# A change to a kernel

A Trainium2 kernel in raw Bass. Each change is traced through the code before it is run; then its result is given, and at the end why.

## The inputs

From the reference program:

~~~python
kernel_name = 'mk_conv_seq_d1_conv_nchw256_r4_248427'
_drawn_inputs = setup_inputs
def setup_inputs(seed: int=0):
    np.random.seed(seed)
    _w = jnp.asarray
    def _rec_inputs():
        import jax
        import jax.numpy as jnp
        _gk = jax.random.key(seed)
        x = 7.22e-05 + 1 * jax.random.normal(jax.random.fold_in(_gk, 1), (8, 64, 16, 16), jnp.float32)
        return x
    x = _rec_inputs()
    def _L0_conv_setup():
        import jax, jax.numpy as jnp
        import numpy as np
        EPS = 1e-05
        GROUPS = 32
        def group_norm(x, w, b):
            B, C, H, W = x.shape
            g = GROUPS
            xr = x.reshape(B, g, C // g, H * W)
            mean = xr.mean(axis=(2, 3), keepdims=True)
            var = xr.var(axis=(2, 3), keepdims=True)
            h = ((xr - mean) / jnp.sqrt(var + EPS)).reshape(B, C, H, W)
            return h * w[None, :, None, None] + b[None, :, None, None]
        key = jax.random.key(seed)
        ks = jax.random.split(key, 7)
        B, C, H, W = (8, 64, 16, 16)
        d = C // 8
        x = jax.random.normal(ks[0], (B, C, H, W), dtype=jnp.float32)
        norm_w = 1.0 + 0.1 * jax.random.normal(ks[1], (C,), dtype=jnp.float32)
        norm_b = 0.1 * jax.random.normal(ks[2], (C,), dtype=jnp.float32)
        s = 1.0 / np.sqrt(C)
        Wq = jax.random.normal(ks[3], (d, C), dtype=jnp.float32) * s
        Wk = jax.random.normal(ks[4], (d, C), dtype=jnp.float32) * s
        Wv = jax.random.normal(ks[5], (C, C), dtype=jnp.float32) * s
        Wproj = jax.random.normal(ks[6], (C, C), dtype=jnp.float32) * s
        gamma = jnp.full((1,), 0.5, dtype=jnp.float32)
        return {'x': x, 'norm_w': norm_w, 'norm_b': norm_b, 'Wq': Wq, 'Wk': Wk, 'Wv': Wv, 'Wproj': Wproj, 'gamma': gamma}
    _L0_conv_all = _L0_conv_setup()
    _L0_conv_in = {k: v for k, v in _L0_conv_all.items() if k in ('norm_w', 'norm_b', 'Wq', 'Wk', 'Wv', 'Wproj', 'gamma')}
    del _L0_conv_all
    return {'x': x, 'L0_conv_norm_w': _L0_conv_in['norm_w'], 'L0_conv_norm_b': _L0_conv_in['norm_b'], 'L0_conv_Wq': _L0_conv_in['Wq'], 'L0_conv_Wk': _L0_conv_in['Wk'], 'L0_conv_Wv': _L0_conv_in['Wv'], 'L0_conv_Wproj': _L0_conv_in['Wproj'], 'L0_conv_gamma': _L0_conv_in['gamma']}
def setup_inputs(seed=0):
    import zlib
    import numpy as np
    out = dict(_drawn_inputs(seed))
    spreads = {}
    factors = {'L0_conv_norm_w': 2.878}
    for name, (base, spread) in spreads.items():
        noise = np.random.default_rng([zlib.crc32(name.encode()), seed]).standard_normal(out[name].shape)
        drawn = base * np.exp(spread * noise) if base else spread * noise
        out[name] = jnp.asarray(drawn.astype(out[name].dtype))
    for name, factor in factors.items():
        out[name] = (out[name] * factor).astype(out[name].dtype)
    return out
~~~

## The kernel

This version passes the check below.

~~~python
from contextlib import ExitStack
import concourse.bass as bass
from concourse import mybir
ALU = mybir.AluOpType
ACT = mybir.ActivationFunctionType
AX_X = mybir.AxisListType.X
F32 = mybir.dt.float32
F32R = mybir.dt.float32r
BF16 = mybir.dt.bfloat16
B, C, HH, WW = 8, 64, 16, 16
N = HH * WW
GROUPS = 32
CPG = C // GROUPS
D = C // 8
EPS = 1e-5
SCALE = float(D) ** -0.5
P = 128
PAIRS = B // 2
QUADS = B // 4
UW = 2 * C
PARTS = 4
ROWS = PARTS * D
NH = N // P
NORM_W, NORM_B, GAMMA, QMASK, KMASK = range(5)
WQ = KMASK + 1
WK = WQ + 2 * ROWS
WV = WK + 2 * ROWS
WPROJ = WV + P
PACK_COLS = WPROJ + P
WARM = (3840, 512, 1536, 1024, 1024, 1024)
def build_attention(nc, x, pack, out):
    x_pairs = x.rearrange("(j s) c n -> j (s c) n", s=2)
    out_pairs = out.rearrange("(j s) c n -> j (s c) n", s=2)
    with ExitStack() as ctx:
        def sb(name, shape, dt=F32):
            return ctx.enter_context(nc.sbuf_tensor(name, shape, dt))
        def bank(name):
            return ctx.enter_context(nc.psum_tensor(name, [P, 512], F32))
        def sem(name):
            return ctx.enter_context(nc.semaphore(name))
        X = sb("X", [P, PAIRS, N])
        par = sb("par", [P, PACK_COLS])
        zeros = sb("zeros", [P, 512], BF16)
        neg_half_g = sb("neg_half_g", [P, P])
        ident = sb("ident", [P, P])
        ident_r = sb("ident_r", [P, P], F32R)
        neg_ones = sb("neg_ones", [P, P], F32R)
        exponent = sb("exponent", [P, 2])
        warm_exp = sb("warm_exp", [P, 1])
        stats = sb("stats", [P, PAIRS, 6])
        mv = sb("mv", [P, PAIRS, 2])
        dev = sb("dev", [P, PAIRS])
        dev2 = sb("dev2", [P, PAIRS])
        var = sb("var", [P, PAIRS])
        negm_w = sb("negm_w", [P, PAIRS])
        rstd = sb("rstd", [P, PAIRS])
        mul = sb("mul", [P, PAIRS])
        add = sb("add", [P, PAIRS])
        H = sb("H", [P, PAIRS, N])
        WU = sb("WU", [P, P])
        QKhi = sb("QKhi", [P, QUADS, 2 * N], F32R)
        Qs = sb("Qs", [P, QUADS, N], F32R)
        Ks = sb("Ks", [P, QUADS, N], F32R)
        U = sb("U", [P, PAIRS, NH, 2, UW])
        mx = sb("mx", [P, PAIRS, 2, NH])
        MXC = sb("MXC", [P, PAIRS, NH, P], F32R)
        MXT = sb("MXT", [P, PAIRS, N], F32R)
        E = sb("E", [P, B, NH, N])
        rec = sb("rec", [P, PAIRS, NH * 2])
        Z = sb("Z", [P, PAIRS, NH, 2, C])
        Y = sb("Y", [P, PAIRS, N])
        bank_qk = [bank("qk0"), bank("qk1")]
        bank_m = bank("bank_m")
        bank_u = bank("bank_u")
        bank_st = [bank("st0"), bank("st1")]
        bank_s = [bank("s0"), bank("s1")]
        bank_gn = bank_st
        bank_pv = [bank_qk[0], bank_u]
        bank_t = bank_qk[1]
        x_in = [sem(f"x_in{j}") for j in range(PAIRS)]
        par_in = sem("par_in")
        zeros_set, mxc_zeroed, neg_g_set, ident_set = sem("zeros_set"), sem("mxc_zeroed"), sem("neg_g_set"), sem("ident_set")
        exponent_set, identr_set = sem("exponent_set"), sem("identr_set")
        ones_set, pool_chain = sem("ones_set"), sem("pool_chain")
        stats_done, mv_done, group_stats = sem("stats_done"), sem("mv_done"), sem("group_stats")
        dev_done, dev2_done, var_done, negm_w_done = sem("dev_done"), sem("dev2_done"), sem("var_done"), sem("negm_w_done")
        rstd_done, mul_done, add_done = sem("rstd_done"), sem("mul_done"), sem("add_done")
        h_dve, h_act = sem("h_dve"), sem("h_act")
        wu_ready, wu_kept = sem("wu_ready"), sem("wu_kept")
        qk_ready, qk_high, qk_stacked = sem("qk_ready"), sem("qk_high"), sem("qk_stacked")
        u_ready, u_kept = sem("u_ready"), sem("u_kept")
        s_ready, max_done, max_high, max_cols = sem("s_ready"), sem("max_done"), sem("max_high"), sem("max_cols")
        max_turned, max_rows = sem("max_turned"), sem("max_rows")
        st_ready, exp_done = sem("st_ready"), sem("exp_done")
        pv_ready, rec_done, z_done, turned = sem("pv_ready"), sem("rec_done"), sem("z_done"), sem("turned")
        y_done, y_out = sem("y_done"), sem("y_out")
        block = ctx.enter_context(nc.Block())
        @block.sync
        def _(sp):
            for j in (0, 2):
                sp.dma_start(X[:, j, :], x_pairs[j]).then_inc(x_in[j], 16)
            for j in range(PAIRS):
                sp.wait_ge(y_done, j + 1)
                sp.dma_start(out_pairs[j], Y[:, j, :]).then_inc(y_out, 16)
            sp.wait_ge(y_out, 16 * PAIRS)
        @block.gpsimd
        def _(pool):
            nc.gpsimd.memset(ident[:], 0.0).then_inc(pool_chain, 1)
            nc.gpsimd.memset(neg_half_g[:], -1.0 / CPG).then_inc(pool_chain, 1)
            pool.wait_ge(pool_chain, 1)
            nc.gpsimd.affine_select(out=ident[:], in_=ident[:], compare_op=ALU.not_equal, fill=1.0, base=0,
                                    pattern=[[-1, P]], channel_multiplier=1).then_inc(ident_set, 1)
            blocks = neg_half_g[:].rearrange("p (g c) -> p g c", c=CPG)
            pool.wait_ge(pool_chain, 2)
            nc.gpsimd.affine_select(out=blocks, in_=blocks, compare_op=ALU.is_ge, fill=0.0, base=0,
                                    pattern=[[-CPG, P // CPG], [0, CPG]], channel_multiplier=1).then_inc(pool_chain, 1)
            pool.wait_ge(pool_chain, 3)
            nc.gpsimd.affine_select(out=blocks, in_=blocks, compare_op=ALU.is_ge, fill=0.0, base=CPG - 1,
                                    pattern=[[CPG, P // CPG], [0, CPG]], channel_multiplier=-1).then_inc(neg_g_set, 1)
            nc.gpsimd.memset(exponent[:], -0.5).then_inc(exponent_set, 1)
            nc.gpsimd.memset(neg_ones[:].bitcast(F32), -1.0).then_inc(ones_set, 1)
            nc.gpsimd.memset(MXC[:].rearrange("p j h c -> p (j h c)").bitcast(F32), 0.0).then_inc(mxc_zeroed, 1)
            nc.gpsimd.memset(U[:].rearrange("p j h s c -> p (j h s) c")[:, :, C:UW], 1.0).then_inc(ones_set, 1)
            pool.wait_ge(exponent_set, 1)
            for q in range(QUADS):
                two = slice(2 * q, 2 * q + 2)
                pool.wait_ge(var_done, q + 1)
                nc.gpsimd.tensor_tensor(rstd[:, two], var[:, two], exponent[:], ALU.pow).then_inc(rstd_done, 1)
        @block.scalar
        def _(act):
            for j in (1, 3):
                act.dma_start(X[:, j, :], x_pairs[j]).then_inc(x_in[j], 16)
            act.dma_start(par[:], pack).then_inc(par_in, 16)
            act.wait_ge(zeros_set, 1)
            nc.scalar.activation(warm_exp[:], zeros[:, 0:1], ACT.Exp)
            def keep_high(q):
                act.wait_ge(qk_ready, q + 1)
                for t in range(2):
                    cols = slice(t * N, (t + 1) * N)
                    nc.scalar.copy(QKhi[:, q, cols], bank_qk[q][:, cols]).then_inc(qk_high, 1)
            def norm_odd(q):
                j = 2 * q + 1
                act.wait_ge(add_done, 2 * (q + 1))
                act.wait_ge(x_in[j], 16)
                nc.scalar.activation(H[:, j, :], X[:, j, :], ACT.Identity, bias=add[:, j:j + 1],
                                     scale=mul[:, j:j + 1]).then_inc(h_act, 1)
            def keep_u(q):
                act.wait_ge(u_ready, q + 1)
                nc.scalar.copy(U[:, 2 * q:2 * q + 2, :, :, 0:C].rearrange("p j h s c -> p (j h s) c"),
                               bank_u[:].rearrange("p (g c) -> p g c", c=C)).then_inc(u_kept, 1)
            def keep_max_rows(p):
                act.wait_ge(max_turned, p + 1)
                half = (p % 2) * N
                nc.scalar.copy(MXT[:, p, :], bank_m[:, half:half + N]).then_inc(max_rows, 1)
            def exps(b):
                act.wait_ge(st_ready, b + 1)
                nc.scalar.activation(E[:, b, :, :].rearrange("p h n -> p (h n)"), bank_st[b % 2][:], ACT.Exp,
                                     scale=SCALE).then_inc(exp_done, 1)
            def keep_wu():
                act.wait_ge(wu_ready, 1)
                nc.scalar.activation(WU[:], bank_m[:, 0:P], ACT.Copy,
                                     scale=par[:, GAMMA:GAMMA + 1]).then_inc(wu_kept, 1)
            act.wait_ge(ident_set, 1)
            nc.scalar.copy(ident_r[:], ident[:]).then_inc(identr_set, 1)
            norm_odd(0)
            keep_wu()
            norm_odd(1)
            keep_high(0)
            keep_u(0)
            keep_high(1)
            keep_u(1)
            for p in range(PAIRS):
                keep_max_rows(p)
                exps(2 * p)
                exps(2 * p + 1)
        @block.vector
        def _(dve):
            nc.vector.memset(zeros[:], 0.0).then_inc(zeros_set, 1)
            def channel_stats(q):
                for j in (2 * q, 2 * q + 1):
                    dve.wait_ge(x_in[j], 16)
                    nc.vector.bn_stats(stats[:, j, :], X[:, j, :]).then_inc(stats_done, 1)
                for j in (2 * q, 2 * q + 1):
                    dve.wait_ge(stats_done, j + 1)
                    nc.vector.bn_aggr(mv[:, j, :], stats[:, j, :]).then_inc(mv_done, 1)
            def group_var(q):
                two = slice(2 * q, 2 * q + 2)
                dve.wait_ge(group_stats, q + 1)
                neg = bank_gn[q][:, 0:4].rearrange("p (j t) -> p t j", t=2)
                nc.vector.tensor_tensor(dev[:, two], neg[:, 0, :], mv[:, two, 0], ALU.add).then_inc(dev_done, 1)
                dve.wait_ge(dev_done, q + 1)
                nc.vector.tensor_tensor(dev2[:, two], dev[:, two], dev[:, two], ALU.mult).then_inc(dev2_done, 1)
                dve.wait_ge(dev2_done, q + 1)
                nc.vector.scalar_tensor_tensor(out=var[:, two], in0=dev2[:, two], scalar=EPS, in1=neg[:, 1, :],
                                               op0=ALU.add, op1=ALU.subtract).then_inc(var_done, 1)
                if q == 0:
                    dve.wait_ge(par_in, 16)
                nc.vector.tensor_scalar(negm_w[:, two], neg[:, 0, :], par[:, NORM_W:NORM_W + 1], None,
                                        ALU.mult).then_inc(negm_w_done, 1)
            def affine(q):
                j = 2 * q
                dve.wait_ge(rstd_done, q + 1)
                nc.vector.tensor_scalar(mul[:, j:j + 2], rstd[:, j:j + 2], par[:, NORM_W:NORM_W + 1], None,
                                        ALU.mult).then_inc(mul_done, 1)
                dve.wait_ge(negm_w_done, q + 1)
                for i in range(2):
                    nc.vector.tensor_scalar(add[:, j + i:j + i + 1], negm_w[:, j + i:j + i + 1],
                                            rstd[:, j + i:j + i + 1], par[:, NORM_B:NORM_B + 1], ALU.mult,
                                            ALU.add).then_inc(add_done, 1)
                dve.wait_ge(mul_done, q + 1)
                dve.wait_ge(add_done, 2 * q + 1)
                nc.vector.tensor_scalar(H[:, j, :], X[:, j, :], mul[:, j:j + 1], add[:, j:j + 1], ALU.mult,
                                        ALU.add).then_inc(h_dve, 1)
            def stack(q):
                for t, (dst, mask) in enumerate(((Qs, QMASK), (Ks, KMASK))):
                    dve.wait_ge(qk_high, 2 * q + 2)
                    cols = slice(t * N, (t + 1) * N)
                    nc.vector.scalar_tensor_tensor(out=dst[:, q, :], in0=QKhi[:, q, cols].bitcast(F32),
                                                   scalar=par[:, mask:mask + 1], in1=bank_qk[q][:, cols],
                                                   op0=ALU.mult, op1=ALU.add).then_inc(qk_stacked, 1)
            def row_max(b):
                dve.wait_ge(s_ready, b + 1)
                nc.vector.tensor_reduce(mx[:, b // 2, b % 2, :], bank_s[b % 2][:].rearrange("p (h m) -> p h m", h=NH),
                                        AX_X, ALU.max).then_inc(max_done, 1)
            def split_max(p):
                r = 2 * ROWS * (p % 2)
                high = MXC[:, p, :, r:r + ROWS + 1:ROWS].rearrange("p h s -> p s h")
                low = MXC[:, p, :, r + 1:r + ROWS + 2:ROWS].rearrange("p h s -> p s h")
                if p == 0:
                    dve.wait_ge(mxc_zeroed, 1)
                dve.wait_ge(max_done, 2 * p + 2)
                nc.vector.tensor_copy(high, mx[:, p, :, :]).then_inc(max_high, 1)
                dve.wait_ge(max_high, p + 1)
                nc.vector.tensor_tensor(low, mx[:, p, :, :], high.bitcast(F32), ALU.subtract).then_inc(max_cols, 1)
            def normalize(p):
                dve.wait_ge(pv_ready, p + 1)
                pv = bank_pv[p % 2][:].rearrange("p (g c) -> p g c", c=P)
                nc.vector.reciprocal(rec[:, p, :].unsqueeze(2), pv[:, :, C:C + 1]).then_inc(rec_done, 1)
                dve.wait_ge(rec_done, p + 1)
                nc.vector.tensor_tensor(Z[:, p, :, :, :].rearrange("p h s c -> p (h s) c"), pv[:, :, 0:C],
                                        rec[:, p, :].unsqueeze(2).to_broadcast([P, NH * 2, C]),
                                        ALU.mult).then_inc(z_done, 1)
            def residual(p):
                dve.wait_ge(turned, p + 1)
                half = (p % 2) * N
                nc.vector.tensor_tensor(Y[:, p, :], bank_t[:, half:half + N], X[:, p, :], ALU.add).then_inc(y_done, 1)
            channel_stats(0)
            channel_stats(1)
            group_var(0)
            group_var(1)
            affine(0)
            affine(1)
            stack(0)
            row_max(0)
            row_max(1)
            split_max(0)
            stack(1)
            for p in range(1, PAIRS):
                row_max(2 * p)
                row_max(2 * p + 1)
                split_max(p)
                if p == PAIRS - 1:
                    normalize(0)
            for p in range(PAIRS):
                if p > 0:
                    normalize(p)
                residual(p)
        @block.tensor
        def _(pe):
            pe.wait_ge(zeros_set, 1)
            def keep_warm(stage, bank):
                left = WARM[stage]
                while left > 0:
                    n = min(left, 512)
                    nc.tensor.matmul(bank[:, 0:n], zeros[:, 0:P], zeros[:, 0:n], start=True, stop=True)
                    left -= n
            def weights_u():
                pe.wait_ge(par_in, 16)
                nc.tensor.matmul(bank_m[:, 0:P], par[:, WV:WV + P], par[:, WPROJ:WPROJ + P], start=True,
                                 stop=True).then_inc(wu_ready, 1)
            def group_stats_of(q):
                if q == 0:
                    pe.wait_ge(neg_g_set, 1)
                pe.wait_ge(mv_done, 2 * q + 2)
                nc.tensor.matmul(bank_gn[q][:, 0:4], neg_half_g[:],
                                 mv[:, 2 * q:2 * q + 2, :].rearrange("p j t -> p (j t)"), start=True,
                                 stop=True).then_inc(group_stats, 1)
            def project_qk(q):
                if q == 0:
                    pe.wait_ge(par_in, 16)
                pe.wait_ge(h_dve, q + 1)
                pe.wait_ge(h_act, q + 1)
                for t, w in enumerate((WQ, WK)):
                    for i, j in enumerate((2 * q, 2 * q + 1)):
                        mm = nc.tensor.matmul(bank_qk[q][2 * ROWS * i:2 * ROWS * (i + 1), t * N:(t + 1) * N],
                                              par[:, w:w + 2 * ROWS], H[:, j, :], start=True, stop=True)
                mm.then_inc(qk_ready, 1)
            def project_u(q):
                if q == 0:
                    pe.wait_ge(wu_kept, 1)
                else:
                    pe.wait_ge(u_kept, q)
                for i, j in enumerate((2 * q, 2 * q + 1)):
                    for h in range(NH):
                        k = (i * NH + h) * P
                        mm = nc.tensor.matmul(bank_u[:, k:k + P], H[:, j, h * P:(h + 1) * P], WU[:], start=True,
                                              stop=True)
                mm.then_inc(u_ready, 1)
            def scores_by_query(p):
                if p % 2 == 0:
                    pe.wait_ge(qk_stacked, p + 2)
                if p >= 1:
                    pe.wait_ge(max_done, 2 * p)
                for h in range(NH):
                    for b in (2 * p, 2 * p + 1):
                        r = ROWS * (b % 4)
                        mm = nc.tensor.matmul(bank_s[b % 2][:, h * N:(h + 1) * N],
                                              Qs[r:r + ROWS, b // 4, h * P:(h + 1) * P], Ks[r:r + ROWS, b // 4, :],
                                              start=True, stop=True)
                        if h == NH - 1:
                            mm.then_inc(s_ready, 1)
            def turn_max(p):
                if p == 0:
                    pe.wait_ge(identr_set, 1)
                else:
                    pe.wait_ge(max_rows, p)
                pe.wait_ge(max_cols, p + 1)
                half = (p % 2) * N
                for h in range(NH):
                    mm = nc.tensor.matmul(bank_m[:, half + h * P:half + (h + 1) * P], MXC[:, p, h, :], ident_r[:],
                                          start=True, stop=True)
                mm.then_inc(max_turned, 1)
            def scores_by_key(p):
                if p >= 1:
                    pe.wait_ge(exp_done, 2 * p)
                for h in range(NH):
                    for b in (2 * p, 2 * p + 1):
                        r = ROWS * (b % 4)
                        nc.tensor.matmul(bank_st[b % 2][:, h * N:(h + 1) * N], Ks[r:r + ROWS, b // 4, h * P:(h + 1) * P],
                                         Qs[r:r + ROWS, b // 4, :], start=(h == 0), stop=False, skip_group_check=True)
                if p == 0:
                    pe.wait_ge(ones_set, 1)
                pe.wait_ge(max_rows, p + 1)
                for h in range(NH):
                    for b in (2 * p, 2 * p + 1):
                        r = ROWS * (b % 4)
                        mm = nc.tensor.matmul(bank_st[b % 2][:, h * N:(h + 1) * N], neg_ones[r:r + 2, :],
                                              MXT[r:r + 2, p, :], start=False, stop=(h == NH - 1),
                                              skip_group_check=True)
                        if h == NH - 1:
                            mm.then_inc(st_ready, 1)
            def weigh_values(p, s):
                if p == 0:
                    pe.wait_ge(ones_set, 2)
                if p % 2 == 0:
                    pe.wait_ge(u_kept, p // 2 + 1)
                if p >= 2:
                    pe.wait_ge(z_done, p - 1)
                b = 2 * p + s
                pe.wait_ge(exp_done, b + 1)
                for h in range(NH):
                    k = (2 * h + s) * P
                    for m in range(NH):
                        mm = nc.tensor.matmul(bank_pv[p % 2][:, k:k + UW], E[:, b, m, h * P:(h + 1) * P],
                                              U[:, p, m, s, :], start=(m == 0), stop=(m == NH - 1))
                if s == 1:
                    mm.then_inc(pv_ready, 1)
            def turn_output(p):
                pe.wait_ge(z_done, p + 1)
                if p >= 1:
                    pe.wait_ge(y_done, p)
                half = (p % 2) * N
                for h in range(NH):
                    mm = nc.tensor.transpose(bank_t[:, half + h * P:half + (h + 1) * P],
                                             Z[:, p, h, :, :].rearrange("p s c -> p (s c)"), ident[:])
                mm.then_inc(turned, 1)
            keep_warm(0, bank_s[0])
            group_stats_of(0)
            keep_warm(1, bank_s[0])
            group_stats_of(1)
            keep_warm(2, bank_s[0])
            weights_u()
            project_qk(0)
            project_u(0)
            project_qk(1)
            scores_by_query(0)
            project_u(1)
            keep_warm(3, bank_qk[0])
            scores_by_query(1)
            turn_max(0)
            keep_warm(4, bank_qk[0])
            scores_by_key(0)
            turn_max(1)
            keep_warm(5, bank_qk[0])
            scores_by_query(2)
            for p in range(PAIRS):
                weigh_values(p, 0)
                if p + 1 < PAIRS:
                    scores_by_key(p + 1)
                if p >= 1:
                    turn_output(p - 1)
                weigh_values(p, 1)
                if p + 3 < PAIRS:
                    scores_by_query(p + 3)
                if p + 2 < PAIRS:
                    turn_max(p + 2)
            turn_output(PAIRS - 1)
def pack_parameters(norm_w, norm_b, Wq, Wk, Wv, Wproj, gamma, np):
    pack = np.zeros((P, PACK_COLS), np.float32)
    part = (np.arange(P) % ROWS) // D
    pack[:, QMASK] = np.where(part >= 2, -1.0, 0.0)
    pack[:, KMASK] = np.where(part % 2 == 1, -1.0, 0.0)
    for s in range(2):
        rows = slice(s * C, (s + 1) * C)
        pack[rows, NORM_W], pack[rows, NORM_B] = norm_w, norm_b
        for part in range(PARTS):
            k = s * ROWS + part * D
            pack[rows, WQ + k:WQ + k + D] = Wq.T
            pack[rows, WK + k:WK + k + D] = Wk.T
        pack[rows, WV + s * C:WV + (s + 1) * C] = Wv
        pack[rows, WPROJ + s * C:WPROJ + (s + 1) * C] = Wproj.T
    pack[:, GAMMA] = gamma[0]
    return pack
def kernel(x, L0_conv_norm_w, L0_conv_norm_b, L0_conv_Wq, L0_conv_Wk, L0_conv_Wv, L0_conv_Wproj, L0_conv_gamma):
    import numpy as np
    import concourse.bacc as bacc
    from concourse.bass_utils import run_bass_kernel_spmd
    x = np.ascontiguousarray(x).reshape(B, C, N)
    pack = pack_parameters(*(np.asarray(v) for v in (L0_conv_norm_w, L0_conv_norm_b, L0_conv_Wq, L0_conv_Wk,
                                                      L0_conv_Wv, L0_conv_Wproj, L0_conv_gamma)), np)
    nc = bacc.Bacc("TRN2", target_bir_lowering=False, num_devices=1)
    arrays = {"x_dram": x, "pack_dram": pack}
    args = [nc.dram_tensor(name, v.shape, F32, kind="ExternalInput").ap() for name, v in arrays.items()]
    out = nc.dram_tensor("out_dram", (B, C, N), F32, kind="ExternalOutput").ap()
    build_attention(nc, *args, out)
    got = run_bass_kernel_spmd(nc, [arrays], core_ids=[0])
    return got.results[0]["out_dram"].reshape(B, C, HH, WW)
~~~

## The check

Each version is built for the chip and then run in the instruction-level simulator with its race detector on. The run must end, and the outputs must be finite and agree with the reference within bounds. A version can fail by a data race, a semaphore race, a deadlock, NaN or inf, wrong values, a read of memory that it has not written, or a refusal by the build. The simulator fills memory that was never written with NaN and refuses most reads of bytes that still belong to an earlier tile.

## Change 1, to the kernel above

~~~diff
--- before.py
+++ after.py
@@ -27,7 +27,7 @@
 WV = WK + 2 * ROWS
 WPROJ = WV + P
 PACK_COLS = WPROJ + P
-WARM = (3840, 512, 1536, 1024, 1024, 1024)
+WARM = (3968, 640, 1536, 512, 1024)
 def build_attention(nc, x, pack, out):
     x_pairs = x.rearrange("(j s) c n -> j (s c) n", s=2)
     out_pairs = out.rearrange("(j s) c n -> j (s c) n", s=2)
@@ -66,17 +66,18 @@
         MXC = sb("MXC", [P, PAIRS, NH, P], F32R)
         MXT = sb("MXT", [P, PAIRS, N], F32R)
         E = sb("E", [P, B, NH, N])
-        rec = sb("rec", [P, PAIRS, NH * 2])
+        rec = sb("rec", [P, PAIRS * NH, 2])
         Z = sb("Z", [P, PAIRS, NH, 2, C])
         Y = sb("Y", [P, PAIRS, N])
-        bank_qk = [bank("qk0"), bank("qk1")]
+        bank_q, bank_k = bank("bank_q"), bank("bank_k")
         bank_m = bank("bank_m")
         bank_u = bank("bank_u")
         bank_st = [bank("st0"), bank("st1")]
         bank_s = [bank("s0"), bank("s1")]
         bank_gn = bank_st
-        bank_pv = [bank_qk[0], bank_u]
-        bank_t = bank_qk[1]
+        last = PAIRS - 1
+        bank_pv = {(p, h): (bank_q, bank_u)[p % 2] if (p, h) != (last, 1) else bank_s[0] for p in range(PAIRS) for h in range(NH)}
+        bank_t = {(p, h): bank_k if (p, h) != (last, 1) else bank_s[1] for p in range(PAIRS) for h in range(NH)}
         x_in = [sem(f"x_in{j}") for j in range(PAIRS)]
         par_in = sem("par_in")
         zeros_set, mxc_zeroed, neg_g_set, ident_set = sem("zeros_set"), sem("mxc_zeroed"), sem("neg_g_set"), sem("ident_set")
@@ -99,10 +100,14 @@
         def _(sp):
             for j in (0, 2):
                 sp.dma_start(X[:, j, :], x_pairs[j]).then_inc(x_in[j], 16)
-            for j in range(PAIRS):
-                sp.wait_ge(y_done, j + 1)
+            for j in range(last):
+                sp.wait_ge(y_done, NH * (j + 1))
                 sp.dma_start(out_pairs[j], Y[:, j, :]).then_inc(y_out, 16)
-            sp.wait_ge(y_out, 16 * PAIRS)
+            for h in range(NH):
+                tokens = slice(h * P, (h + 1) * P)
+                sp.wait_ge(y_done, NH * last + h + 1)
+                sp.dma_start(out_pairs[last][:, tokens], Y[:, last, tokens]).then_inc(y_out, 16)
+            sp.wait_ge(y_out, 16 * (last + NH))
         @block.gpsimd
         def _(pool):
             nc.gpsimd.memset(ident[:], 0.0).then_inc(pool_chain, 1)
@@ -134,13 +139,13 @@
             act.wait_ge(zeros_set, 1)
             nc.scalar.activation(warm_exp[:], zeros[:, 0:1], ACT.Exp)
             def keep_high(q):
-                act.wait_ge(qk_ready, q + 1)
-                for t in range(2):
-                    cols = slice(t * N, (t + 1) * N)
-                    nc.scalar.copy(QKhi[:, q, cols], bank_qk[q][:, cols]).then_inc(qk_high, 1)
+                for t, src in enumerate((bank_q, bank_k)):
+                    act.wait_ge(qk_ready, 2 * q + t + 1)
+                    nc.scalar.copy(QKhi[:, q, t * N:(t + 1) * N], src[:, 0:N]).then_inc(qk_high, 1)
             def norm_odd(q):
                 j = 2 * q + 1
-                act.wait_ge(add_done, 2 * (q + 1))
+                act.wait_ge(mul_done, q + 1)
+                act.wait_ge(add_done, 2 * q + 1)
                 act.wait_ge(x_in[j], 16)
                 nc.scalar.activation(H[:, j, :], X[:, j, :], ACT.Identity, bias=add[:, j:j + 1],
                                      scale=mul[:, j:j + 1]).then_inc(h_act, 1)
@@ -203,20 +208,19 @@
                 nc.vector.tensor_scalar(mul[:, j:j + 2], rstd[:, j:j + 2], par[:, NORM_W:NORM_W + 1], None,
                                         ALU.mult).then_inc(mul_done, 1)
                 dve.wait_ge(negm_w_done, q + 1)
-                for i in range(2):
+                for i in (1, 0):
                     nc.vector.tensor_scalar(add[:, j + i:j + i + 1], negm_w[:, j + i:j + i + 1],
                                             rstd[:, j + i:j + i + 1], par[:, NORM_B:NORM_B + 1], ALU.mult,
                                             ALU.add).then_inc(add_done, 1)
                 dve.wait_ge(mul_done, q + 1)
-                dve.wait_ge(add_done, 2 * q + 1)
+                dve.wait_ge(add_done, 2 * q + 2)
                 nc.vector.tensor_scalar(H[:, j, :], X[:, j, :], mul[:, j:j + 1], add[:, j:j + 1], ALU.mult,
                                         ALU.add).then_inc(h_dve, 1)
             def stack(q):
-                for t, (dst, mask) in enumerate(((Qs, QMASK), (Ks, KMASK))):
-                    dve.wait_ge(qk_high, 2 * q + 2)
-                    cols = slice(t * N, (t + 1) * N)
-                    nc.vector.scalar_tensor_tensor(out=dst[:, q, :], in0=QKhi[:, q, cols].bitcast(F32),
-                                                   scalar=par[:, mask:mask + 1], in1=bank_qk[q][:, cols],
+                for t, (dst, src, mask) in enumerate(((Qs, bank_q, QMASK), (Ks, bank_k, KMASK))):
+                    dve.wait_ge(qk_high, 2 * q + t + 1)
+                    nc.vector.scalar_tensor_tensor(out=dst[:, q, :], in0=QKhi[:, q, t * N:(t + 1) * N].bitcast(F32),
+                                                   scalar=par[:, mask:mask + 1], in1=src[:, 0:N],
                                                    op0=ALU.mult, op1=ALU.add).then_inc(qk_stacked, 1)
             def row_max(b):
                 dve.wait_ge(s_ready, b + 1)
@@ -232,18 +236,19 @@
                 nc.vector.tensor_copy(high, mx[:, p, :, :]).then_inc(max_high, 1)
                 dve.wait_ge(max_high, p + 1)
                 nc.vector.tensor_tensor(low, mx[:, p, :, :], high.bitcast(F32), ALU.subtract).then_inc(max_cols, 1)
-            def normalize(p):
-                dve.wait_ge(pv_ready, p + 1)
-                pv = bank_pv[p % 2][:].rearrange("p (g c) -> p g c", c=P)
-                nc.vector.reciprocal(rec[:, p, :].unsqueeze(2), pv[:, :, C:C + 1]).then_inc(rec_done, 1)
-                dve.wait_ge(rec_done, p + 1)
-                nc.vector.tensor_tensor(Z[:, p, :, :, :].rearrange("p h s c -> p (h s) c"), pv[:, :, 0:C],
-                                        rec[:, p, :].unsqueeze(2).to_broadcast([P, NH * 2, C]),
-                                        ALU.mult).then_inc(z_done, 1)
-            def residual(p):
-                dve.wait_ge(turned, p + 1)
-                half = (p % 2) * N
-                nc.vector.tensor_tensor(Y[:, p, :], bank_t[:, half:half + N], X[:, p, :], ALU.add).then_inc(y_done, 1)
+            def normalize(p, h):
+                k = NH * p + h
+                dve.wait_ge(pv_ready, k + 1)
+                pv = bank_pv[p, h][:, h * 2 * P:(h + 1) * 2 * P].rearrange("p (s c) -> p s c", c=P)
+                nc.vector.reciprocal(rec[:, k, :].unsqueeze(2), pv[:, :, C:C + 1]).then_inc(rec_done, 1)
+                dve.wait_ge(rec_done, k + 1)
+                nc.vector.tensor_tensor(Z[:, p, h, :, :], pv[:, :, 0:C],
+                                        rec[:, k, :].unsqueeze(2).to_broadcast([P, 2, C]), ALU.mult).then_inc(z_done, 1)
+            def residual(p, h):
+                dve.wait_ge(turned, NH * p + h + 1)
+                tokens = slice(h * P, (h + 1) * P)
+                nc.vector.tensor_tensor(Y[:, p, tokens], bank_t[p, h][:, tokens], X[:, p, tokens],
+                                        ALU.add).then_inc(y_done, 1)
             channel_stats(0)
             channel_stats(1)
             group_var(0)
@@ -251,20 +256,17 @@
             affine(0)
             affine(1)
             stack(0)
-            row_max(0)
-            row_max(1)
-            split_max(0)
-            stack(1)
-            for p in range(1, PAIRS):
+            for p in range(PAIRS):
                 row_max(2 * p)
                 row_max(2 * p + 1)
                 split_max(p)
-                if p == PAIRS - 1:
-                    normalize(0)
+                if p == 1:
+                    stack(1)
             for p in range(PAIRS):
-                if p > 0:
-                    normalize(p)
-                residual(p)
+                for h in range(NH):
+                    normalize(p, h)
+                for h in range(NH):
+                    residual(p, h)
         @block.tensor
         def _(pe):
             pe.wait_ge(zeros_set, 1)
@@ -290,11 +292,13 @@
                     pe.wait_ge(par_in, 16)
                 pe.wait_ge(h_dve, q + 1)
                 pe.wait_ge(h_act, q + 1)
-                for t, w in enumerate((WQ, WK)):
+                if q >= 1:
+                    pe.wait_ge(qk_stacked, 2 * q)
+                for dst, w in ((bank_q, WQ), (bank_k, WK)):
                     for i, j in enumerate((2 * q, 2 * q + 1)):
-                        mm = nc.tensor.matmul(bank_qk[q][2 * ROWS * i:2 * ROWS * (i + 1), t * N:(t + 1) * N],
-                                              par[:, w:w + 2 * ROWS], H[:, j, :], start=True, stop=True)
-                mm.then_inc(qk_ready, 1)
+                        mm = nc.tensor.matmul(dst[2 * ROWS * i:2 * ROWS * (i + 1), 0:N], par[:, w:w + 2 * ROWS],
+                                              H[:, j, :], start=True, stop=True)
+                    mm.then_inc(qk_ready, 1)
             def project_u(q):
                 if q == 0:
                     pe.wait_ge(wu_kept, 1)
@@ -349,31 +353,37 @@
                                               skip_group_check=True)
                         if h == NH - 1:
                             mm.then_inc(st_ready, 1)
-            def weigh_values(p, s):
-                if p == 0:
-                    pe.wait_ge(ones_set, 2)
-                if p % 2 == 0:
-                    pe.wait_ge(u_kept, p // 2 + 1)
-                if p >= 2:
-                    pe.wait_ge(z_done, p - 1)
-                b = 2 * p + s
-                pe.wait_ge(exp_done, b + 1)
-                for h in range(NH):
+            def weigh_values(p, h):
+                if h == 0:
+                    if p == 0:
+                        pe.wait_ge(ones_set, 2)
+                        pe.wait_ge(qk_stacked, 2 * QUADS)
+                    if p % 2 == 0:
+                        pe.wait_ge(u_kept, p // 2 + 1)
+                    if p >= 2:
+                        pe.wait_ge(z_done, NH * (p - 1))
+                for s in range(2):
+                    b = 2 * p + s
+                    if h == 0:
+                        pe.wait_ge(exp_done, b + 1)
                     k = (2 * h + s) * P
                     for m in range(NH):
-                        mm = nc.tensor.matmul(bank_pv[p % 2][:, k:k + UW], E[:, b, m, h * P:(h + 1) * P],
+                        mm = nc.tensor.matmul(bank_pv[p, h][:, k:k + UW], E[:, b, m, h * P:(h + 1) * P],
                                               U[:, p, m, s, :], start=(m == 0), stop=(m == NH - 1))
-                if s == 1:
+                if p == last:
                     mm.then_inc(pv_ready, 1)
-            def turn_output(p):
-                pe.wait_ge(z_done, p + 1)
-                if p >= 1:
-                    pe.wait_ge(y_done, p)
-                half = (p % 2) * N
-                for h in range(NH):
-                    mm = nc.tensor.transpose(bank_t[:, half + h * P:half + (h + 1) * P],
-                                             Z[:, p, h, :, :].rearrange("p s c -> p (s c)"), ident[:])
-                mm.then_inc(turned, 1)
+                elif h == NH - 1:
+                    mm.then_inc(pv_ready, NH)
+            def turn_output(p, h):
+                pe.wait_ge(z_done, NH * p + h + 1)
+                if p >= 1 and h == 0:
+                    pe.wait_ge(y_done, NH * p)
+                mm = nc.tensor.transpose(bank_t[p, h][:, h * P:(h + 1) * P],
+                                         Z[:, p, h, :, :].rearrange("p s c -> p (s c)"), ident[:])
+                if p == last:
+                    mm.then_inc(turned, 1)
+                elif h == NH - 1:
+                    mm.then_inc(turned, NH)
             keep_warm(0, bank_s[0])
             group_stats_of(0)
             keep_warm(1, bank_s[0])
@@ -382,29 +392,31 @@
             weights_u()
             project_qk(0)
             project_u(0)
+            keep_warm(3, bank_s[0])
+            scores_by_query(0)
             project_qk(1)
-            scores_by_query(0)
             project_u(1)
-            keep_warm(3, bank_qk[0])
             scores_by_query(1)
             turn_max(0)
-            keep_warm(4, bank_qk[0])
             scores_by_key(0)
+            keep_warm(4, bank_m)
             turn_max(1)
-            keep_warm(5, bank_qk[0])
-            scores_by_query(2)
-            for p in range(PAIRS):
+            for p in range(last):
                 weigh_values(p, 0)
-                if p + 1 < PAIRS:
-                    scores_by_key(p + 1)
+                scores_by_key(p + 1)
                 if p >= 1:
-                    turn_output(p - 1)
+                    for h in range(NH):
+                        turn_output(p - 1, h)
                 weigh_values(p, 1)
-                if p + 3 < PAIRS:
-                    scores_by_query(p + 3)
                 if p + 2 < PAIRS:
+                    scores_by_query(p + 2)
                     turn_max(p + 2)
-            turn_output(PAIRS - 1)
+            weigh_values(last, 0)
+            for h in range(NH):
+                turn_output(last - 1, h)
+            weigh_values(last, 1)
+            for h in range(NH):
+                turn_output(last, h)
 def pack_parameters(norm_w, norm_b, Wq, Wk, Wv, Wproj, gamma, np):
     pack = np.zeros((P, PACK_COLS), np.float32)
     part = (np.arange(P) % ROWS) // D
~~~

### Trace

1. The diff, hunk by hunk.
 - `WARM`: five stages instead of six, 3968/640/1536/512/1024.
 - `rec` becomes `[P, 8, 2]`, still 16 fp32 per partition. `bank_qk` becomes `bank_q`, `bank_k`. `bank_pv` and `bank_t` become dictionaries keyed (p, h), with (3,1) on `bank_s[0]` and `bank_s[1]`.
 - SP: three whole stores, then two half stores. `y_done` now counts halves, and the last wait is `y_out` 80.
 - ACT: `keep_high` waits on `qk_ready` per tensor; `norm_odd` waits on `mul_done` and the first `add_done`.
 - DVE `affine`: add column order (1, 0). `stack` reads `bank_q`, `bank_k`.
 - DVE `normalize` and `residual` are split by h. The body runs all four row-max pairs, with `stack(1)` after p = 1, then all normalizations.
 - PE: `project_qk` gains a `qk_stacked` wait. `weigh_values` and `turn_output` go by h.
 - PE order: `scores_by_query(2)` leaves the prefix, and the loop issues `scores_by_query(p + 2)` instead of `p + 3`.

2. Do the new banks fit? Two for q and k, one m, one u, two st, two s: eight, as before. `rec` does not grow. The warm calls are `keep_warm(0..2, bank_s[0])`, `keep_warm(3, bank_s[0])` and `keep_warm(4, bank_m)`, so the indices 0 to 4 match a tuple of five.

3. Can `norm_odd(0)` read column 1 of `add` too early? DVE now writes i = 1 first, giving `add_done` 1, and ACT waits for 1. For q = 1 the first two increments come from q = 0 and the third is column 3, which is the j that `norm_odd(1)` uses. The scale column is covered by `act.wait_ge(mul_done, q + 1)`. DVE's own H write waits for `add_done` 2q+2, so column j has landed. Ordered.

4. Can `project_qk(1)` overwrite `bank_q` while q = 0 is being read? The readers are the ACT copies and the DVE stacks. `stack(0)` waits for `qk_high` 1 and 2, and PE waits for `qk_stacked` 2. Both engines' reads of both banks are therefore over. Within a q, ACT may read `bank_k` while DVE reads `bank_q`, and PE may write `bank_k` while ACT reads `bank_q`; those are different banks.

5. Does `keep_warm(4, bank_m)` hit an ACT read of `bank_m`? The WU copy ended before `wu_kept` 1, which `project_u(0)` awaited. The copy in `keep_max_rows(0)` ended before `max_rows` 1, which `scores_by_key(0)` awaited just ahead of the warm matmuls. Pair 1 is turned afterwards. Closed by `pe.wait_ge(max_rows, p + 1)`.
 `keep_warm(3, bank_s[0])` runs before any row max exists to read that bank.

6. Prefix liveness. DVE: `stack(0)`, `row_max(0)`, `row_max(1)`, `split_max(0)`, `row_max(2)`, `row_max(3)`, `split_max(1)`, `stack(1)`.
 PE: `scores_by_query(0)` after `qk_stacked` 2 gives `s_ready` 2. `project_qk(1)` takes `qk_ready` to 4, and `project_u(1)` passes on `u_kept` 1. `scores_by_query(1)` waits for `max_done` 2, then gives `s_ready` 4. `turn_max(0)` needs `max_cols` 1, `scores_by_key(0)` needs `max_rows` 1, and `turn_max(1)` needs `max_cols` 2.
 ACT passes `keep_high(1)` and `keep_u(1)` before `keep_max_rows(0)`; their inputs are issued before `turn_max(0)`. The prefix drains.

7. Loop trip p = 0 on PE. `weigh_values(0, 0)` waits for `ones_set` 2, `qk_stacked` 4, `u_kept` 1 and `exp_done` 1 and 2. `stack(1)` sits right after `split_max(1)` on DVE, so 4 arrives, and the write into `bank_q` follows every stack read. `scores_by_key(1)` needs `exp_done` 2 and `max_rows` 2, both reachable. `weigh_values(0, 1)` adds 2 to `pv_ready`. Then `scores_by_query(2)` needs `max_done` 4 and brings `s_ready` to 6; `turn_max(2)` needs `max_cols` 3.
 DVE does `row_max(4)`, `row_max(5)`, `split_max(2)`, which satisfies that.

8. Where is DVE now? The loop `for p in range(PAIRS)` has one more trip, p = 3, ahead of any normalization. `row_max(6)` executes `dve.wait_ge(s_ready, b + 1)`, which is `s_ready` 7. Three calls of `scores_by_query` have added two each, so the value is 6. Only `scores_by_query(3)` can raise it.

9. Loop trip p = 1 on PE. `weigh_values(1, 0)` writes `bank_u` after `exp_done` 3 and 4. `scores_by_key(2)` waits for `exp_done` 4 and `max_rows` 3; ACT supplies the latter because `turn_max(2)` has been issued. Then comes `if p >= 1: for h in range(NH): turn_output(p - 1, h)`, so `turn_output(0, 0)` waits for `z_done` 1. `scores_by_query(p + 2)`, which is pair 3, stands later in this same trip, after `weigh_values(1, 1)`.

10. Who raises `z_done` to 1? Only `normalize(0, 0)`. In the earlier code `if p == PAIRS - 1: normalize(0)` stood after `split_max(3)` as well, but PE had issued `scores_by_query(3)` in trip p = 0, through `p + 3`. Now it is issued in trip p = 1, behind the transpose. On DVE `normalize(0, 0)` stands behind `row_max(6)`. The cycle is: PE waits for `z_done` 1 ahead of `scores_by_query(3)`, and DVE waits for `s_ready` 7 ahead of `normalize(0, 0)`.

11. Could either queue pass its wait? DVE is a strict FIFO. TensorE may pull only LDWEIGHTS ahead, and MATMULs stay in program order, as the Trainium skill says on its tensor engine page. ACT finishes pair 2's exponentials and then waits for `max_turned` 4, which PE also withholds. SP waits for `y_done` 2. No other engine increments either semaphore, so the cycle holds on every schedule.

12. The remaining places, briefly. `pv_ready` and `turned` are raised by NH = 2 on the last matmul for p < 3 and by 1 per half for p = 3, so the counts 2p+h+1 agree. For (3,1), `bank_s[0]` is free once `row_max(6)` has run, and `z_done` 4, required at p = 3, comes after it on DVE. `y_out` 80 equals five stores of 16. None of these is reached.

13. Weighing: no unordered access was found before trip p = 1, and the bank reuse is covered by the waits quoted. The PE/DVE cycle in step 10 is certain and is met first. The forecast is that the run cannot end.

Verdict before the run: it deadlocks (chance of passing: 2 in 100).

### Result

The version deadlocked.

~~~text
DeadlockException: Deadlock detected!
simulate(): machine quiescent with 22 timeline(s) still parked — deadlock:
  core 0 I-136: parked on SemWait { wait: SyncWait { sync_type: semaphore, id: 136, ant_name: Some("max_turned"), wait_mode: sem_ge_imm, wait_value: Some(4), wait_reg: None }, receive_overhead_ns: 8 }
  core 0 I-225: parked on SemWait { wait: SyncWait { sync_type: semaphore, id: 132, ant_name: Some("s_ready"), wait_mode: sem_ge_imm, wait_value: Some(7), wait_reg: None }, receive_overhead_ns: 7 }
[cut]
~~~

## Trying a fix

Step 10 found this cycle: the message shows DVE's wait for `s_ready` 7 and ACT's for `max_turned` 4. Pair 0 must be normalized before `row_max(6)`; after `split_max(2)` its `pv_ready` inputs are already issued. This keeps PE's new `scores_by_query(p + 2)` order.

~~~diff
--- before.py
+++ after.py
@@ -263,7 +263,11 @@
                 if p == 1:
                     stack(1)
+                if p == last - 1:
+                    for h in range(NH):
+                        normalize(0, h)
             for p in range(PAIRS):
-                for h in range(NH):
-                    normalize(p, h)
+                if p > 0:
+                    for h in range(NH):
+                        normalize(p, h)
                 for h in range(NH):
                     residual(p, h)
~~~

`row_max(4)` already needs matmuls issued behind `weigh_values(0, 1)`, so `normalize(0, h)` can run there and raise `z_done` to 2. PE then passes both transposes and issues `scores_by_query(3)`. The guard `p > 0` keeps the final `z_done` at 8. Later, `z_done` 4 still follows `row_max(6)` and `row_max(7)`, protecting both `bank_s` reuses. The main risk is a hidden race in the split tail, never reached before; the recounted waits find none. Chance of passing: 90 in 100.

The patched version passed the check.

The pass confirms that the run now ends and that the split tail is ordered in the simulator; the patched version was not run on a chip. The patch cures the fault. It keeps the change's order on PE and moves only DVE's work: pair 0's normalization now precedes `row_max(6)` and `row_max(7)`, while both the starting kernel and change 1 had it after `split_max(3)`. PE could be mended instead, by issuing `scores_by_query(p + 2)` ahead of `turn_output(p - 1, h)`.

## Why change 1 failed

The deciding rule is that two waits on two in-order queues never end when the only increment that each needs lies behind the other. That they stand so here comes from the code. In the starting kernel `scores_by_query(p + 3)` issued pair 3 in trip p = 0, ahead of the first transpose, which protected the late `normalize(0)`. The Trainium skill's hang guide lists unsatisfiable semaphore waits as a cause of hangs, so a chip would hang too.

The trace in hindsight. The forecast was right, and steps 8 to 10 decided it. The DVE and ACT waits in the message match steps 8 and 11; PE's wait rests on the code. One sentence is too wide: step 12 ends with "None of these is reached", but step 7 already has `weigh_values(0, 1)` raise `pv_ready` by 2 in trip p = 0. The forecast does not depend on the slip. The failing run stopped before the last pair, so it did not settle step 12's reuse of `bank_s[0]` and `bank_s[1]` there; the patched version keeps that reuse and ran clean in the simulator.

To carry over. When a change delays the issue of one stage on PE, as from `p + 3` to `p + 2`, walk both in-order queues trip by trip. A wait may stand ahead of an increment that the other engine needs, as long as the increment that ends this wait does not itself lie, directly or through a third engine's waits, behind the other engine's wait for that increment.
